# A change to a kernel

A Trainium2 kernel in raw Bass. Each change is traced through the code before it is run; then its result is given, and at the end why.

## The inputs

From the reference program:

~~~python
kernel_name = 'mk_flamingo_gated_d1_seqx_r8_8b3bd0'
~~~

The reference program's inputs, by name, type and shape:

~~~text
x: float32 [2, 256, 256]
ctx_512: float32 [2, 512, 64]
g_xattn: float32 [1]
g_ffn: float32 [1]
L0_xattn_Wq: float32 [256, 256]
L0_xattn_Wkv_expand: float32 [512, 64]
L0_xattn_Wout: float32 [256, 256]
L0_ffn_router_weight: float32 [64, 256]
L0_ffn_gate_up_proj: float32 [64, 256, 192]
L0_ffn_down_proj: float32 [64, 96, 256]
~~~

## The kernel

This version passes the check below. Parts that the changes do not touch are left out, as marked.

~~~python
from contextlib import ExitStack
import concourse.bass as bass
from concourse import mybir
ALU = mybir.AluOpType
ACT = mybir.ActivationFunctionType
AX = mybir.AxisListType
F32 = mybir.dt.float32
BF16 = mybir.dt.bfloat16
F16 = mybir.dt.float16
F32R = mybir.dt.float32r
U32 = mybir.dt.uint32
P = 128
B, S, H = 2, 256, 256
NH, HD, L = 16, 16, 64
E, I, TOPK, CAP = 64, 96, 8, 128
TILES = B * S // P
QT = S // P
# ... lines 18 to 20 left out
QUADS = B * NH // 4
# ... lines 22 to 24 left out
WORK = 4352
XW = H + E
Y_RING = 4
XE_RING = 5
XE_SEMS = 8
# ... lines 30 to 32 left out
NO_TOKEN = TILES * P
NO_ROW = EARLY * CAP
CHUNK = 4
ROUTES = ((0, 1), (2,), (3,))
ROWS = GATHERED * TOPK
RANKS = TILES * TOPK
SINGLES = 9
FIRST_FOUND = 5
FAR = 1024
MAGIC = float(3 << 22)
NOT_CHOSEN = -1e30
# ... lines 44 to 48 left out
def flamingo_moe(nc, x, ctx_kv, g_xattn, g_ffn, wq, wkv, wout, router, gate_up, down, out):
    with ExitStack() as stack:
        def sb(name, shape, dt=F32):
            return stack.enter_context(nc.sbuf_tensor(name, shape, dt))
        def sem(name):
            return stack.enter_context(nc.semaphore(name))
        scores = stack.enter_context(nc.psum_tensor("scores", [P, 4, 512], F32))
        bank = [scores[:, j, :] for j in range(4)]
        bank += [stack.enter_context(nc.psum_tensor(f"bank{i}", [P, 512], F32)) for i in range(4, 8)]
        xn2_dram = nc.dram_tensor("xn2_dram", (TILES * P + 1, XW), F32, kind="Internal").ap()
        ye_dram = nc.dram_tensor("ye_dram", (EARLY * CAP + 1, H), F32, kind="Internal").ap()
        gate_w = sb("gate_w", [P, E, KC * 2 * I])
        down_all = sb("down_all", [P, E, H])
        x_sb = sb("x_sb", [P, TILES, H])
        xn = sb("xn", [P, TILES, H])
# ... lines 64 to 69 left out
        earlier = sb("earlier", [P, P], BF16)
# ... lines 71 to 74 left out
        gates = sb("gates", [P, 2])
        parity = sb("parity", [P, 2])
        minus_one = sb("minus_one", [P, 2])
# ... lines 78 to 83 stand in the diff
        logvar = sb("logvar", [P, TILES])
        rstd = sb("rstd", [P, TILES])
        negtop = sb("negtop", [P, TILES])
        rmean = sb("rmean", [P, 1])
        sum8 = sb("sum8", [P, TILES])
        exp8 = sb("exp8", [P, TILES, TOPK])
        share = sb("share", [P, TILES])
        place1 = sb("place1", [P, TILES, E])
        slot_token = sb("slot_token", [P, E], U32)
        row8 = sb("row8", [P, ROWS], U32)
        rT = sb("rT", [P, KC, E])
        expert_far = sb("expert_far", [P, E])
        xe = sb("xe", [P, XE_RING, XW])
        scatter = [sb(f"scatter{b}", [P, TILES * P], F32R) for b in range(2)]
        y_high = [sb(f"y_high{b}", [P, H], F32R) for b in range(2)]
        y_low = [sb(f"y_low{b}", [P, H], F32R) for b in range(2)]
        work = sb("work", [P, WORK])
        def carver(tensor, words):
            used = [0]
            def take(n, dt=F32, parts=P):
                a = tensor[0:parts, used[0]:used[0] + n]
                used[0] += n
                assert used[0] <= words
                return a if dt == F32 else a.bitcast(dt)
            return take
        down_w, zero_row = down_all[0:I], down_all[I:I + 1].rearrange("p e h -> p (e h)")[:, 0:XW]
        reserved = gate_w[:, RESERVED:E, :].rearrange("p e n -> p (e n)")
        reserved_words = (E - RESERVED) * KC * 2 * I
        take = carver(reserved, reserved_words)
# ... lines 113 to 122 left out
        take = carver(reserved, reserved_words)
        take(reserved_words - RANK_CHUNKS * CHUNK * KC * 2 * I)
        rank_expert = take(RANKS * E // 2, F16).rearrange("p (r e) -> p r e", e=E)
        rank_place = [take(TOPK * CAP // 2, F16).rearrange("p (k s) -> p k s", s=CAP) for _ in range(TILES)]
        take = carver(xe[:].rearrange("p r n -> p (r n)"), XE_RING * XW)
        wq_sb = take(KC * H).rearrange("p (o i) -> p o i", o=KC)
        wout_sb = take(KC * H).rearrange("p (o i) -> p o i", o=KC)
        tops = take(2 * QT * P).rearrange("p (y t c) -> p y t c", y=2, t=QT)
        take = carver(work, WORK)
        woT = take(GROUPS * H).rearrange("p (g n) -> p g n", g=GROUPS)
        attT = take(GROUPS * S).rearrange("p (g t) -> p g t", g=GROUPS)
        rden = take(S)
        x1T = take(QT * KC * P).rearrange("p (t k n) -> p t k n", t=QT, k=KC)
        router_sb = take(H, parts=E)
        shifted = [take(S) for _ in range(2)]
        take = carver(work, WORK)
        onehot = [take(TILES * P // 2, F16).rearrange("p (t s) -> p t s", t=TILES) for _ in range(2)]
        y_sb = [take(H) for _ in range(Y_RING)]
# ... lines 141 to 145 left out
        rp = take(TILES * E).rearrange("p (t e) -> p t e", t=TILES)
        rp2 = take(TILES * E).rearrange("p (t e) -> p t e", t=TILES)
        far = take(TILES * E).rearrange("p (t e) -> p t e", t=TILES)
        rselb = take(TILES * E // 2, BF16).rearrange("p (t e) -> p t e", t=TILES)
        top = take(RANKS).rearrange("p (t k) -> p t k", t=TILES)
        far8 = take(RANKS)
# ... lines 152 to 157 stand in the diff
        def xe_of(e):
            if e < XE_RING:
                return xe[:, e, :], 0
            if e < XE_SEMS:
                at = (e - XE_RING) * XW
                return xn[:].rearrange("p t h -> p (t h)")[:, at:at + XW], 0
            at = (e - XE_SEMS) * XW
            return used_gates[:, at:at + XW], used_up(at + XW)
        def weight_of(e):
            return xe_of(e)[0][:, H + e:H + e + 1]
        def row_of(c):
            at = (E - XE_SEMS) * XW + c * H
            return used_gates[:, at:at + H], used_up(at + H)
        def y_bank(e):
            return bank[0 if e % 2 else 2]
        x_in = [sem(f"x_in{b}") for b in range(B)]
        wq_in, ctx_in, wkv_in, wout_in, router_in, gates_in = (
            sem(n) for n in ("wq_in", "ctx_in", "wkv_in", "wout_in", "router_in", "gates_in"))
        gate_w_in, down_w_in = sem("gate_w_in"), sem("down_w_in")
        gate_w_late_in = [sem(f"gate_w_late_in{c}") for c in range((E - RESERVED) // CHUNK)]
        ident_built, eps_built, consts, warm_built = sem("ident_built"), sem("eps_built"), sem("consts"), sem("warm_built")
        parity_built, v_zeroed, k_act, k_dve = sem("parity_built"), sem("v_zeroed"), sem("k_act"), sem("k_dve")
        wkv_turned, ctx_turned, wq_turned, router_turned, wout_turned, xn_turned = (
            sem(n) for n in ("wkv_turned", "ctx_turned", "wq_turned", "router_turned", "wout_turned", "xn_turned"))
        wqT_done, wkvT_done, ctxT_done, woT_done, rT_done = (
            sem(n) for n in ("wqT_done", "wkvT_done", "ctxT_done", "woT_done", "rT_done"))
        xn_done, xnT_act, xnT_dve = sem("xn_done"), sem("xnT_act"), sem("xnT_dve")
        var_done, log_done, rstd_done = sem("var_done"), sem("log_done"), sem("rstd_done")
        k_mm, v_mm, v_done = sem("k_mm"), sem("v_mm"), sem("v_done")
        q_mm, q_act, q_dve = sem("q_mm"), sem("q_act"), sem("q_dve")
        scored, topped, tops_turned, shifted_done = (sem(n) for n in ("scored", "topped", "tops_turned", "shifted_done"))
        scored_again, exped, causal, pv_done = (sem(n) for n in ("scored_again", "exped", "causal", "pv_done"))
        router_centred = sem("router_centred")
        den_logged, rden_done = sem("den_logged"), sem("rden_done")
# ... lines 192 to 197 stand in the diff
        onehot_done, slots_mm, slots_done, rows_ready = (
            sem(n) for n in ("onehot_done", "slots_mm", "slots_done", "rows_ready"))
        places_known, distances, ranked_act, ranked_done, ranked_mm, all_slots = (
            sem(n) for n in ("places_known", "distances", "ranked_act", "ranked_done", "ranked_mm", "all_slots"))
        xe_in = [sem(f"xe_in{i}") for i in range(XE_SEMS)]
        xe_turned, xeT_done, gu_mm, silu_done, hid_done, hid_turned, hT_done, y_mm, y_done = (
            sem(n) for n in ("xe_turned", "xeT_done", "gu_mm", "silu_done", "hid_done", "hid_turned",
                             "hT_done", "y_mm", "y_done"))
        y_out = [sem(f"y_out{i}") for i in range(Y_RING)]
        y_high_done, y_low_done, scatter_done, scattered = (
            sem(n) for n in ("y_high_done", "y_low_done", "scatter_done", "scattered"))
        zero_built, zero_stored = sem("zero_built"), sem("zero_stored")
        row_in = [sem(f"row_in{c}") for c in range(ROWS)]
        shared_done, out_act, out_dve, stored = sem("shared_done"), sem("out_act"), sem("out_dve"), sem("stored")
        dve_step = sem("dve_step")
# ... lines 213 to 217 left out
        def turned_tops_in(i):
            return bank[4 if i == 0 else 7 if i < QUADS - 1 else 0]
# ... lines 220 to 225 left out
            return (bank[7], bank[7], bank[2])[n]
        def turned_in(n):
            return (bank[7], bank[3], bank[4])[n]
# ... lines 229 to 235 stand in the diff
            return spread_in(e) + 2
        def halves(b):
            return b[:].rearrange("p (g t) -> p g t", g=GROUPS)
        block = stack.enter_context(nc.Block())
        @block.sync
        def _(sp):
            def load_x(b):
                sp.dma_start(x_sb[:, QT * b:QT * b + QT, :], x_tiles[:, QT * b:QT * b + QT, :]).then_inc(x_in[b], 16)
            load_x(0)
            sp.dma_start(wq_sb, wq.rearrange("(o p) i -> p o i", p=P)).then_inc(wq_in, 16)
            load_x(1)
            sp.dma_start(wout_sb, wout.rearrange("(o p) i -> p o i", p=P)).then_inc(wout_in, 16)
            sp.dma_start(router_sb, router).then_inc(router_in, 16)
            sp.wait_ge(x_in[0], 16)
            sp.wait_ge(wkv_in, 16)
            sp.wait_ge(ctx_in, 32)
            sp.wait_ge(wq_in, 16)
            sp.wait_ge(x_in[1], 16)
            def load_gate(e, n, signal):
                sp.dma_start(gate_w[:, e:e + n, :].rearrange("p e (c f) -> p e c f", c=KC),
                             gate_up[e:e + n].rearrange("e (c p) f -> p e c f", c=KC)).then_inc(signal, 16)
            for e in range(0, E, CHUNK):
                if e < RESERVED:
                    load_gate(e, CHUNK, gate_w_in)
                sp.dma_start(down_w[:, e:e + CHUNK, :],
                             down[e:e + CHUNK].rearrange("e i h -> i e h")).then_inc(down_w_in, 16)
            sp.wait_ge(zero_built, 1)
# ... lines 263 to 275 stand in the diff
            for e in range(EARLY):
                sp.wait_ge(y_done, e + 1)
                sp.dma_start(ye_dram[e * CAP:e * CAP + CAP, :], y_sb[e % Y_RING]).then_inc(y_out[e % Y_RING], 16)
                late = RESERVED + e - LATE_FROM
                if RESERVED <= late < E:
                    if late == E - RANK_CHUNKS * CHUNK:
                        sp.wait_ge(all_slots, 1)
                    load_gate(late, 1, gate_w_late_in[(late - RESERVED) // CHUNK])
            sp.wait_ge(out_act, 1)
            sp.dma_start(out_tiles[:, 0, :], xn[:, 0, :]).then_inc(stored, 16)
            sp.wait_ge(out_dve, 1)
            sp.dma_start(out_tiles[:, SHARED, :], xn[:, SHARED, :]).then_inc(stored, 16)
            sp.wait_ge(stored, 16 * TILES)
        @block.gpsimd
        def _(pool):
# ... lines 291 to 315 left out
            def count_up(out, pattern, base, per_partition):
                const(pool.iota(out, pattern=pattern, base=base, channel_multiplier=per_partition,
                                allow_small_or_imprecise_dtypes=True))
# ... lines 319 to 324 stand in the diff
            pool.wait_ge(consts, n_consts[0])
            pool.memset(zero_row, 0.0).then_inc(zero_built, 1)
            pool.wait_ge(zero_built, 1)
# ... lines 328 to 334 stand in the diff
            for i in range(QUADS):
                causal_probs(i)
            last_token, last_row = pool.to_reg(NO_TOKEN), pool.to_reg(NO_ROW)
            for t in ROUTES[0]:
# ... lines 339 to 344 stand in the diff
                rows, free_after = xe_of(e)
                if e < SINGLES:
                    pool.wait_ge(slots_done, e + 1)
# ... lines 348 to 351 left out
                if e >= SINGLES:
                    pool.wait_ge(gu_mm, max(free_after, e - LEAD - (e - SINGLES) // GAIN))
                pool.indirect_dma_start(
                    out=rows, out_offset=None, in_=xn2_dram,
                    in_offset=bass.IndirectOffsetOnAxis(ap=slot_token[:, e:e + 1], axis=0),
                    bounds_check=last_token, oob_is_err=False).then_inc(xe_in[e % XE_SEMS], 16)
# ... lines 358 to 360 left out
            for c in range(ROWS):
                rows, free_after = row_of(c)
                pool.wait_ge(gu_mm, max(free_after, min(E, ROWS_FROM + 2 * c // 3)))
                pool.indirect_dma_start(
                    out=rows, out_offset=None, in_=ye_dram,
                    in_offset=bass.IndirectOffsetOnAxis(ap=row8[:, c:c + 1], axis=0),
                    bounds_check=last_row, oob_is_err=False).then_inc(row_in[c], 16)
        @block.tensor
        def _(pe):
# ... lines 370 to 374 left out
            def stay_warm(b, times):
                for _ in range(times):
                    nc.tensor.matmul(b[:], warm[:], warm[:].unsqueeze(1).broadcast_to([P, 4, P]), start=True, stop=True)
# ... lines 378 to 392 left out
            def score(i):
# ... lines 394 to 399 left out
                for qt, cols in enumerate((slice(0, P), slice(P, 3 * P))):
                    for j in range(4):
                        rows, at = slice(HP * j, HP * j + HP), b * S
# ... lines 403 to 407 left out
            def turn_tops(i):
                pe.wait_ge(topped, 2 * i + 2)
                turn_blocks([(tops[:, i % 2, t, :], turned_tops_in(i)[:, t * P:t * P + P]) for t in range(QT)], tops_turned)
            def score_again(i, p):
                b, g, y = quad_of(i)
                pe.wait_ge(shifted_done, i + 1)
                if i or p:
                    pe.wait_ge(exped, 4 * i + 2 * p)
                for kt, cols in enumerate((slice(0, 2 * P), slice(2 * P, 3 * P))):
                    for j in (2 * p, 2 * p + 1):
                        rows, at = slice(HP * j, HP * j + HP), b * S
                        last = nc.tensor.matmul(bank[4 + j % 2][:, cols], kT[rows, y, g, at + kt * P:at + kt * P + P],
                                                shifted[i % 2][rows, kt * P:S], start=(kt == 0), stop=True,
                                                skip_group_check=True)
                        if kt:
# ... lines 423 to 432 stand in the diff
                        last = nc.tensor.matmul(bank[6][HP * j:HP * j + HP, den * S + kt * P:den * S + S], weights,
                                                probT[i % 2][:, j, kt * 2 * P:2 * P + kt * P],
                                                start=(y == 0 and kt == 0 and den == 0),
                                                stop=(y == 1 and kt == 1), skip_group_check=True)
                if kt:
                    last.then_inc(pv_done, 1)
            def project(n):
                pe.wait_ge(attT_done, GROUPS * (1 if n == 0 else B))
                for c, t in enumerate(ROUTES[n]):
                    for g in range(GROUPS):
                        last = nc.tensor.matmul(projected_in(n)[:, c * H:c * H + H], attT[:, g, t % QT * P:t % QT * P + P],
                                                woT[:, g, :], start=(g == 0), stop=(g == GROUPS - 1))
                last.then_inc(projected, 1)
            def turn_x1(n):
                pe.wait_ge(x1_done, n + 1)
                turn_blocks([(x_sb[:, t, k * P:k * P + P], turned_in(n)[:, (c * KC + k) * P:(c * KC + k + 1) * P])
                             for c, t in enumerate(ROUTES[n]) for k in range(KC)], x1_turned)
            def logits(n):
                pe.wait_ge(x1T_done, n + 1)
                for t in ROUTES[n]:
                    for k in range(KC):
                        last = nc.tensor.matmul(logits_of(t), x1T[:, t % QT, k, :], rT[:, k, :],
                                                start=(k == 0), stop=(k == KC - 1))
                last.then_inc(logits_done, 1)
            def count(n):
                pe.wait_ge(selected, n + 1)
                for c, t in enumerate(ROUTES[n]):
                    for q in range(t + 1):
                        last = nc.tensor.matmul(counts_of(n)[:, c, :], earlier[:] if q == t else ones[:],
                                                rselb[:, q, :], start=(q == 0), stop=(q == t))
                last.then_inc(counted, 1)
# ... lines 464 to 477 left out
            pe.wait_ge(xn_done, QT)
# ... lines 479 to 494 left out
            for i in range(QUADS):
# ... lines 496 to 523 left out
                if i == 0:
# ... lines 525 to 531 left out
                    stay_warm(bank[6], 4)
                elif i == 1:
                    for g in range(GROUPS):
                        queries(g, 1, bank[7][:, g * S:g * S + S])
                elif i == 2:
                    values_in(1, bank[7])
                elif i == 3:
# ... lines 539 to 541 left out
                elif i == 4:
# ... lines 543 to 545 left out
                elif i == 5:
                    project(0)
                elif i == 6:
                    turn_x1(0)
                elif i == 7:
                    stay_warm(bank[3], 3)
                    count(0)
                if i:
                    attend(i - 1, 0)
                score_again(i, 1)
                if i:
# ... lines 557 to 579 stand in the diff
                pe.wait_ge(onehot_done, e + 1)
                if e:
                    pe.wait_ge(slots_done, e)
                for t in range(TILES):
                    last = nc.tensor.matmul(bank[0][:, 0:1], onehot[e % 2][:, t, :], ids16[:, t:t + 1],
                                            start=(t == 0), stop=(t == TILES - 1))
                last.then_inc(slots_mm, 1)
            def find_ranked(t):
                if t == 0:
                    pe.wait_ge(ranked_act, 1)
                else:
                    pe.wait_ge(ranked_done, t)
# ... lines 592 to 598 stand in the diff
                if e:
                    pe.wait_ge(xeT_done, e)
                rows = xe_of(e)[0][:, 0:H].rearrange("s (c p) -> s c p", c=KC)
# ... lines 602 to 614 left out
            def scatter_of(e):
# ... lines 616 to 618 left out
                for t in range(SHARED if e < EARLY else TILES):
                    first = t >= SHARED and e == EARLY
                    for part in (0, 1):
                        last = nc.tensor.matmul(bank[6 + t // 2][:, t % 2 * H:t % 2 * H + H],
                                                scatter[e % 2][:, t * P:t * P + P], (y_high, y_low)[part][e % 2][:],
                                                start=(first and t % 2 == 0 and part == 0),
                                                stop=(e == E - 1 and part == 1), skip_group_check=True)
                    if e == E - 1 and t == SHARED - 1:
                        last.then_inc(shared_done, 1)
                last.then_inc(scattered, 1)
            def down_of(e):
                pe.wait_ge(hT_done, e + 1)
                if e >= 2:
                    pe.wait_ge(y_done, e - 1)
                elif e == 1:
                    pe.wait_ge(slots_done, SINGLES)
                nc.tensor.matmul(y_bank(e)[:, 0:H], hT[e % 2], down_w[:, e, :], start=True, stop=True).then_inc(y_mm, 1)
            def turn_hidden(e):
                pe.wait_ge(hid_done, e + 1)
# ... lines 638 to 647 stand in the diff
                if 0 <= s < E:
# ... lines 649 to 658 stand in the diff
                            pe.wait_ge(all_slots, 1)
                        scatter_of(e)
                if 0 <= s - 2 < E:
# ... lines 662 to 667 stand in the diff
        def _(act):
            copy = nc.scalar.copy
            act.dma_start(wkv_sb, wkv.rearrange("(p r) l -> p r l", r=4)).then_inc(wkv_in, 16)
            for b in range(B):
                act.dma_start(ctx_sb[:, QT * b:QT * b + QT, :],
                              ctx_kv[b, 0:S, :].rearrange("(p t) l -> p t l", t=QT)).then_inc(ctx_in, 16)
            nc.scalar.preload_act_table_set("natural_log_exp_and_others")
            def spread(n, tiles):
                act.wait_ge(eps_built, 1)
                act.wait_ge(var_done, n + 1)
                nc.scalar.activation(logvar[:, tiles], mv[:, tiles, 1], ACT.Ln, bias=eps[:]).then_inc(log_done, 1)
                act.wait_ge(log_done, n + 1)
                nc.scalar.activation(rstd[:, tiles], logvar[:, tiles], ACT.Exp, scale=-0.5).then_inc(rstd_done, 1)
            def keys(y, b):
                nc.scalar.activation(kT[:, y, :, b * S:b * S + S], halves(bank[5 + b]), ACT.Identity,
                                     bias=minus_one[:, y:y + 1], scale=parity[:, y:y + 1]).then_inc(k_act, 1)
            def keep_values(b, a):
                v_in = a[:].rearrange("p (t h d) -> p t h d", t=QT, d=HD)
                for y in range(2):
                    copy(v_sb[:, QT * b:QT * b + QT, y::2, y * HD:y * HD + HD], v_in[:, :, y::2, :]).then_inc(v_done, 1)
            def queries(y, b, into, a):
                nc.scalar.activation(into, a, ACT.Copy, scale=parity[:, y:y + 1]).then_inc(q_act, 1)
# ... lines 690 to 693 left out
            spread(0, slice(0, QT))
            act.wait_ge(wq_turned, 1)
            nc.scalar.activation(wqT.rearrange("p k n -> p (k n)"), bank[4][:], ACT.Copy,
                                 scale=float(HD) ** -0.5).then_inc(wqT_done, 1)
# ... lines 698 to 712 left out
            def exps(i, p):
                if i >= 2 and p == 0:
                    act.wait_ge(pv_done, i - 1)
                for j in (2 * p, 2 * p + 1):
                    act.wait_ge(scored_again, 4 * i + j + 1)
                    nc.scalar.activation(probT[i % 2][:, j, :], bank[4 + j % 2][:, 0:3 * P], ACT.Exp).then_inc(exped, 1)
            def invert_sums(pair):
                act.wait_ge(pv_done, 2 * pair + 2)
                if pair:
                    act.wait_ge(attT_done, pair)
                nc.scalar.activation(rden, bank[6][:, S:2 * S], ACT.Ln).then_inc(den_logged, 1)
                act.wait_ge(den_logged, pair + 1)
                nc.scalar.activation(rden, rden, ACT.Exp, scale=-1.0).then_inc(rden_done, 1)
            def keep_x1T(n):
                act.wait_ge(x1_turned, n + 1)
                tiles = slice(0, QT) if n == 0 else slice(n - 1, n)
                wide = len(ROUTES[n]) * KC * P
                copy(x1T[:, tiles].rearrange("p t k n -> p (t k n)"), turned_in(n)[:, 0:wide]).then_inc(x1T_done, 1)
            def exp_logits(n):
# ... lines 732 to 738 stand in the diff
            for i in range(QUADS):
                if i >= 3 and i % 2:
                    invert_sums(i // 2 - 1)
                if i == 6:
                    spread(2, slice(0, QT))
# ... lines 744 to 747 left out
                elif i == 1:
# ... lines 749 to 751 left out
                elif i == 2:
                    act.wait_ge(v_mm, 2)
                    keep_values(1, bank[7])
                elif i == 3:
# ... lines 756 to 758 left out
                    nc.scalar.activation(tgates[:], gates[:], ACT.Exp, scale=2.0).then_inc(gates_exped, 1)
                elif i == 4:
                    act.wait_ge(router_turned, 1)
                    copy(rT[:].rearrange("p k n -> p (k n)"), bank[7][:, 0:KC * E]).then_inc(rT_done, 1)
                elif i == 6:
                    keep_x1T(0)
# ... lines 765 to 784 stand in the diff
                    act.wait_ge(xe_turned, e + 1)
                    if e >= 2:
                        act.wait_ge(gu_mm, e - 1)
                    copy(xeT[e % 2].rearrange("p k t -> p (k t)"), bank[1][:, 0:KC * P]).then_inc(xeT_done, 1)
                if 0 <= s < E:
# ... lines 790 to 793 left out
                    nc.scalar.activation(sil[e % 2], bank[3 + e % 2][:, 0:I], ACT.Silu).then_inc(silu_done, 1)
                if 0 <= s - 2 < E:
# ... lines 796 to 800 left out
                    nc.scalar.activation(y_sb[e % Y_RING], y_bank(e)[:, 0:H], ACT.Copy,
                                         scale=weight_of(e)).then_inc(y_done, 1)
# ... lines 803 to 809 left out
            for t in range(SHARED):
                copy(xn[:, t, :], bank[6][:, t * H:t * H + H]).then_inc(out_act, 1)
            act.wait_ge(out_act, 2)
            act.dma_start(out_tiles[:, 1, :], xn[:, 1, :]).then_inc(stored, 16)
            act.wait_ge(out_dve, 2)
            act.dma_start(out_tiles[:, SHARED + 1, :], xn[:, SHARED + 1, :]).then_inc(stored, 16)
        @block.vector
        def _(dve):
            v = nc.vector
            steps = [0]
            def then(ins):
                steps[0] += 1
                ins.then_inc(dve_step, 1)
                dve.wait_ge(dve_step, steps[0])
# ... lines 824 to 837 left out
            def moments(tiles):
                for t in tiles:
                    last = v.bn_stats(stats[:, t, :], x_sb[:, t, :])
                then(last)
                for t in tiles:
                    last = v.bn_aggr(mv[:, t, :], stats[:, t, :])
                last.then_inc(var_done, 1)
            def normalise(n, tiles, signal):
                dve.wait_ge(rstd_done, n + 1)
                for t in tiles:
                    v.tensor_scalar(xn[:, t, :], x_sb[:, t, :], mv[:, t, 0:1], rstd[:, t:t + 1],
                                    ALU.subtract, ALU.mult).then_inc(signal, 1)
# ... lines 850 to 864 left out
            def normalise_values(pair):
# ... lines 866 to 868 left out
                v.tensor_tensor(attT[:, pair % GROUPS, :], bank[6][:, 0:S], rden, ALU.mult).then_inc(attT_done, 1)
# ... lines 870 to 877 left out
            def queries(g, a):
                v.tensor_scalar(qT[:, 0, g, 0:S], a, parity[:, 0:1], None, ALU.mult).then_inc(q_dve, 1)
            def keys(y, b):
                v.tensor_scalar(kT[:, y, :, b * S:b * S + S], halves(bank[5 + b]), parity[:, y:y + 1],
                                minus_one[:, y:y + 1], ALU.mult, ALU.add).then_inc(k_dve, 1)
# ... lines 883 to 886 left out
            normalise(1, range(QT, TILES), xn_done)
# ... lines 888 to 890 left out
            def open_gates():
                dve.wait_ge(gates_exped, 1)
                then(v.tensor_scalar(tgates[:], tgates[:], 1.0, None, ALU.add))
                then(v.reciprocal(tgates[:], tgates[:]))
                v.tensor_scalar(tgates[:], tgates[:], -2.0, 1.0, ALU.mult, ALU.add).then_inc(tanh_done, 1)
            def centre_router():
                dve.wait_ge(router_in, 16)
                then(v.tensor_reduce(rmean[0:E], router_sb, AX.X, ALU.add))
                then(v.tensor_scalar(rmean[0:E], rmean[0:E], 1.0 / H, None, ALU.mult))
                v.tensor_scalar(router_sb, router_sb, rmean[0:E], None, ALU.subtract).then_inc(router_centred, 1)
            def residual(n):
                dve.wait_ge(tanh_done, 1)
                dve.wait_ge(projected, n + 1)
                for c, t in enumerate(ROUTES[n]):
# ... lines 905 to 932 stand in the diff
                tiles = tiles_of(n)
                dve.wait_ge(selected, n + 1)
                then(v.tensor_tensor(far[:, tiles, :], rselb[:, tiles, :],
                                     expert_far[:].unsqueeze(1).broadcast_to([P, len(ROUTES[n]), E]), ALU.mult))
            def place(n):
                tiles = tiles_of(n)
                dve.wait_ge(counted, n + 1)
                v.scalar_tensor_tensor(out=place1[:, tiles, :], in0=counts_of(n), scalar=1.0, in1=rselb[:, tiles, :],
                                       op0=ALU.add, op1=ALU.mult).then_inc(placed, 1)
            def rank_experts(b):
                tiles, ranks = slice(QT * b, QT * b + QT), slice(QT * b * TOPK, QT * (b + 1) * TOPK)
                dve.wait_ge(placed, 1 if b == 0 else len(ROUTES))
                then(v.tensor_tensor(far[:, tiles, :], far[:, tiles, :], place1[:, tiles, :], ALU.subtract))
                for t in range(QT * b, QT * b + QT):
                    last = v.max(far8[:, t * TOPK:t * TOPK + TOPK], far[:, t, :])
                then(last)
                then(v.tensor_scalar(up8[:, ranks], far8[:, ranks], 1.0 / FAR, 0.2495, ALU.mult, ALU.add))
                then(v.tensor_scalar(up8[:, ranks], up8[:, ranks], MAGIC, -MAGIC, ALU.add, ALU.add))
                v.scalar_tensor_tensor(out=place8[:, ranks], in0=up8[:, ranks], scalar=float(FAR),
                                       in1=far8[:, ranks], op0=ALU.mult, op1=ALU.subtract).then_inc(places_known, 1)
                dve.wait_ge(places_known, b + 1)
            def mark_experts(b, part):
                t = QT * b + part
                ranks = slice(t * TOPK, t * TOPK + TOPK)
                then(v.tensor_tensor(rank_expert[:, ranks, :], expert_up[:].unsqueeze(1).broadcast_to([P, TOPK, E]),
                                     up8[:, ranks].unsqueeze(2).broadcast_to([P, TOPK, E]), ALU.is_equal))
                then(v.tensor_scalar(rank_expert[:, ranks, :], rank_expert[:, ranks, :], ids[:, t:t + 1], None, ALU.mult))
# ... lines 960 to 963 left out
            def read_ranked():
                dve.wait_ge(ranked_mm, TILES)
                v.tensor_scalar(slot_token[:, SINGLES:E], bank[7][:, TILES * E + SINGLES:TILES * E + E],
                                float(NO_TOKEN), None, ALU.add).then_inc(all_slots, 1)
            def find_rows():
                up, place_in = up8[:, SHARED * TOPK:RANKS], place8[:, SHARED * TOPK:RANKS]
                past, row = past8[:, 0:ROWS], far8[:, SHARED * TOPK:RANKS]
                v.tensor_scalar(past, place_in, float(CAP), float(NO_ROW), ALU.is_gt, ALU.mult)
                then(v.scalar_tensor_tensor(out=row, in0=up, scalar=-float(CAP), in1=place_in, op0=ALU.mult, op1=ALU.add))
                then(v.scalar_tensor_tensor(out=row, in0=row, scalar=float(E * CAP - 1), in1=past,
                                            op0=ALU.add, op1=ALU.max))
                v.tensor_scalar(row8[:], row, float(NO_ROW), None, ALU.min).then_inc(rows_ready, 1)
            def add_row(c):
                t = SHARED + c // TOPK
                dve.wait_ge(row_in[c], 16)
                then(v.tensor_tensor(x_sb[:, t, :], x_sb[:, t, :], row_of(c)[0], ALU.add))
            for i in range(QUADS):
# ... lines 981 to 984 left out
                if i == 6:
                    normalise(2, ROUTES[0], xn2_done)
                if i >= 3 and i % 2:
                    normalise_values(i // 2 - 1)
                if i + 1 < QUADS:
                    find_tops(i + 1)
                if i == 2:
                    centre_router()
                if i == 4:
# ... lines 994 to 1022 stand in the diff
                for t in range(TILES):
                    last = v.tensor_scalar(onehot[e % 2][:, t, :], slot1[:], place1[:, t, e:e + 1], None, ALU.is_equal)
                last.then_inc(onehot_done, 1)
            def read_slots(e):
                dve.wait_ge(slots_mm, e + 1)
                v.tensor_scalar(slot_token[:, e:e + 1], bank[0][:, 0:1], float(NO_TOKEN), None,
                                ALU.add).then_inc(slots_done, 1)
            dve.wait_ge(placed, len(ROUTES))
            def hide(e):
                dve.wait_ge(silu_done, e + 1)
                if e >= 2:
                    dve.wait_ge(hid_turned, e - 1)
                v.tensor_tensor(hid[e % 2], sil[e % 2], bank[3 + e % 2][:, I:2 * I], ALU.mult).then_inc(hid_done, 1)
            for e in range(FIRST_FOUND):
# ... lines 1037 to 1065 stand in the diff
                elif s == 20:
                    find_rows()
                for e in range(E):
# ... lines 1069 to 1075 left out
                    dve.wait_ge(y_done, e + 1)
                    v.tensor_copy(y_high[e % 2][:], y_sb[e % Y_RING]).then_inc(y_high_done, 1)
                    dve.wait_ge(y_high_done, e + 1)
                    v.tensor_tensor(y_low[e % 2][:], y_sb[e % Y_RING], y_high[e % 2][:].bitcast(F32),
                                    ALU.subtract).then_inc(y_low_done, 1)
# ... lines 1081 to 1084 left out
            for t in range(SHARED, TILES):
                v.tensor_tensor(xn[:, t, :], bank[6 + t // 2][:, t % 2 * H:t % 2 * H + H], x_sb[:, t, :],
# ... lines 1087 to 1089 left out
_OUTS = [((B, S, H), 'float32')]
# ... lines 1091 to 1108 left out
~~~

## The check

Each version is built for the chip and then run in the instruction-level simulator with its race detector on. The run must end, and the outputs must be finite and agree with the reference within bounds. A version can fail by a data race, a semaphore race, a deadlock, NaN or inf, wrong values, a read of memory that it has not written, or a refusal by the build. The simulator fills memory that was never written with NaN and refuses most reads of bytes that still belong to an earlier tile.

## Change 1, to the kernel above

~~~diff
--- before.py
+++ after.py
@@ -78,6 +78,7 @@
         warm = sb("warm", [P, P], BF16)
         tgates = sb("tgates", [P, 2])
         eps = sb("eps", [P, 1])
+        no_token = sb("no_token", [P, 1], U32)
         one = sb("one", [P, 1])
         stats = sb("stats", [P, TILES, 6])
         mv = sb("mv", [P, TILES, 2])
@@ -152,6 +153,9 @@
         up8 = take(RANKS)
         place8 = take(RANKS)
         past8 = take(RANKS)
+        take = carver(work, WORK)
+        take(2048)
+        unread = take(XW)
         used_gates = gate_w[:].rearrange("p e n -> p (e n)")
         def used_up(word):
             return (word - 1) // (KC * 2 * I) + 1
@@ -192,6 +196,8 @@
         attT_done, projected, x1_done = (sem(n) for n in ("attT_done", "projected", "x1_done"))
         gates_exped, tanh_done = sem("gates_exped"), sem("tanh_done")
         xn2_done, xn2_stored, xn2_first_stored = sem("xn2_done"), sem("xn2_stored"), sem("xn2_first_stored")
+        unread_in, xn2_pool, weighted_pool = sem("unread_in"), sem("xn2_pool"), sem("weighted_pool")
+        summed, share_done = sem("summed"), sem("share_done")
         x1_turned, x1T_done, logits_done = sem("x1_turned"), sem("x1T_done"), sem("logits_done")
         top_done, logits_exped, selected, counted, placed, weighted = (
             sem(n) for n in ("top_done", "logits_exped", "selected", "counted", "placed", "weighted"))
@@ -229,7 +235,7 @@
         def tiles_of(n):
             return slice(ROUTES[n][0], ROUTES[n][-1] + 1)
         def found_in(s):
-            return {0: (5,), 1: (6,), 2: (7, 8)}.get(s, ())
+            return (FIRST_FOUND + s - 1,) if 1 <= s <= SINGLES - FIRST_FOUND else ()
         def spread_in(e):
             return e + (4 if e < 8 else 3 if e < 16 else 2)
         def scattered_in(e):
@@ -263,13 +269,16 @@
             sp.dma_start(xn2_dram[NO_TOKEN:NO_TOKEN + 1, :], zero_row).then_inc(zero_stored, 16)
             sp.dma_start(ye_dram[NO_ROW:NO_ROW + 1, :], zero_row[:, 0:H]).then_inc(zero_stored, 16)
             def store_weights(n):
-                sp.wait_ge(weighted, n + 1)
+                if n == 0:
+                    sp.wait_ge(weighted, 1)
+                else:
+                    sp.wait_ge(weighted_pool, n)
                 tiles = tiles_of(n)
                 sp.dma_start(xn2_dram[tiles.start * P:tiles.stop * P, H:XW].rearrange("(t p) e -> p t e", p=P),
                              rp[:, tiles, :]).then_inc(xn2_stored, 16)
             store_weights(0)
             for t in range(QT, TILES):
-                sp.wait_ge(xn2_done, t + 1)
+                sp.wait_ge(xn2_pool, t - QT + 1)
                 sp.dma_start(xn2_dram[t * P:t * P + P, 0:H], xn[:, t, :]).then_inc(xn2_stored, 16)
             store_weights(1)
             store_weights(2)
@@ -319,6 +328,7 @@
             count_up(slot1[:], [[1, P]], 1, 0)
             count_up(ids[:], [[P, TILES]], -NO_TOKEN, 1)
             count_up(ids16[:], [[P, TILES]], -NO_TOKEN, 1)
+            count_up(no_token[:], [[0, 1]], NO_TOKEN, 0)
             count_up(tokens[:], [[1, TILES * P]], 0, 0)
             count_up(expert_up[:], [[-1, E]], E, 0)
             count_up(expert_far[:], [[-FAR, E]], E * FAR, 0)
@@ -328,7 +338,7 @@
             def causal_probs(i):
                 for p in range(2):
                     pool.wait_ge(exped, 4 * i + 2 * p + 2)
-                    for c in (0, 2):
+                    for c in (2, 0) if p == 0 else (0, 2):
                         part = probT[i % 2][:, 2 * p:2 * p + 2, c * P:c * P + P]
                         pool.affine_select(out=part, in_=part, compare_op=ALU.is_ge, fill=0.0, base=0,
                                            pattern=[[0, 2], [1, P]], channel_multiplier=-1).then_inc(causal, 1)
@@ -339,6 +349,20 @@
                 pool.wait_ge(xn2_done, t + 1)
                 pool.dma_start(xn2_dram[t * P:t * P + P, 0:H], xn[:, t, :]).then_inc(xn2_first_stored, 16)
             pool.wait_ge(zero_stored, 32)
+            pool.indirect_dma_start(
+                out=unread, out_offset=None, in_=xn2_dram,
+                in_offset=bass.IndirectOffsetOnAxis(ap=no_token[:], axis=0),
+                bounds_check=last_token, oob_is_err=False).then_inc(unread_in, 16)
+            pool.wait_ge(rstd_done, 4)
+            for t in range(QT, TILES):
+                pool.tensor_scalar(xn[:, t, :], x_sb[:, t, :], mv[:, t, 0:1], rstd[:, t:t + 1],
+                                   ALU.subtract, ALU.mult).then_inc(xn2_pool, 1)
+            pool.wait_ge(share_done, 1)
+            for t in range(QT, TILES):
+                pool.wait_ge(logits_exped, t + 1)
+                pool.tensor_scalar(rp[:, t, :], rp[:, t, :], share[:, t:t + 1], tgates[:, 1:2],
+                                   ALU.mult, ALU.mult).then_inc(weighted_pool, 1)
+            pool.wait_ge(unread_in, 16)
             pool.wait_ge(xn2_first_stored, 16 * QT)
             pool.wait_ge(xn2_stored, 16 * (QT + len(ROUTES)))
             for e in range(E):
@@ -423,10 +447,9 @@
                             last.then_inc(scored_again, 1)
             def attend(i, kt):
                 b, g, y = quad_of(i)
-                if kt == 0:
-                    pe.wait_ge(causal, 4 * i + 4)
-                    if y == 0 and i:
-                        pe.wait_ge(attT_done, i // 2)
+                pe.wait_ge(causal, 4 * i + 3 + kt)
+                if kt == 0 and y == 0 and i:
+                    pe.wait_ge(attT_done, i // 2)
                 for den in (0, 1):
                     for j in range(4):
                         weights = ones_of[:, y, :] if den else v_sb[:, QT * b + kt, 8 * g + 2 * j + y, :]
@@ -557,23 +580,24 @@
                     attend(i - 1, 1)
                 if i == 6:
                     logits(0)
-            stay_warm(bank[3], 8)
+            stay_warm(bank[3], 4)
             attend(QUADS - 1, 0)
             attend(QUADS - 1, 1)
             stay_warm(bank[3], 6)
             project(1)
             project(2)
-            pe.wait_ge(exped, 4 * QUADS)
-            stay_warm(bank[5], 6)
             turn_x1(1)
+            stay_warm(bank[1], 2)
+            turn_x1(2)
             logits(1)
-            turn_x1(2)
+            stay_warm(bank[1], 2)
             logits(2)
-            for n in (1, 2):
-                count(n)
+            stay_warm(bank[1], 3)
+            count(1)
             for t in range(SHARED):
                 nc.tensor.matmul(bank[6][:, t * H:t * H + H], ident[:], x_sb[:, t, :], start=(t == 0), stop=False,
                                  skip_group_check=True)
+            count(2)
             pe.wait_ge(gate_w_in, 16 * (RESERVED // CHUNK))
             pe.wait_ge(down_w_in, 16 * (E // CHUNK))
             def find_slots(e):
@@ -592,7 +616,7 @@
                 for k in range(TOPK):
                     r = t * TOPK + k
                     last = nc.tensor.matmul(bank[7][:, TILES * E:TILES * E + E], rank_place[t][:, k, :],
-                                            rank_expert[:, r, :], start=(r == 0), stop=(r == RANKS - 1))
+                                            rank_expert[:, r, :], start=(t == 1 and k == 0), stop=(r == RANKS - 1))
                 last.then_inc(ranked_mm, 1)
             def turn_rows(e):
                 pe.wait_ge(xe_in[e % XE_SEMS], 16 * (e // XE_SEMS) + 16)
@@ -638,10 +662,13 @@
                 if e:
                     pe.wait_ge(hT_done, e)
                 nc.tensor.transpose(bank[5][0:I, 0:P], hid[e % 2], ident[:]).then_inc(hid_turned, 1)
-            stay_warm(bank[0], 5)
+            find_ranked(1)
+            stay_warm(bank[1], 2)
             for e in range(FIRST_FOUND):
                 find_slots(e)
-                stay_warm(bank[4], 2)
+                if e + 1 < FIRST_FOUND:
+                    stay_warm(bank[4], 2)
+            find_ranked(0)
             for s in range(-1, E + 4):
                 if s + 1 < E and s:
                     turn_rows(s + 1)
@@ -649,10 +676,6 @@
                     gate_up_of(s)
                 if s == 0:
                     turn_rows(s + 1)
-                for e in found_in(s):
-                    find_slots(e)
-                if s in (1, 3, 4, 5):
-                    find_ranked((1, 3, 4, 5).index(s))
                 for e in range(E):
                     if scattered_in(e) == s and s < E:
                         if e == EARLY:
@@ -662,6 +685,10 @@
                     down_of(s - 2)
                 if 0 <= s - 1 < E:
                     turn_hidden(s - 1)
+                for e in found_in(s):
+                    find_slots(e)
+                if s in (4, 5):
+                    find_ranked(s - 2)
                 if s >= E:
                     scatter_of(s - 4)
         @block.scalar
@@ -732,7 +759,7 @@
                 act.wait_ge(top_done, n + 1)
                 for t in ROUTES[n]:
                     nc.scalar.activation(exp8[:, t, :], top[:, t, :], ACT.Exp, bias=negtop[:, t:t + 1],
-                                         scale=rstd[:, t:t + 1], accum_out=sum8[:, t:t + 1])
+                                         scale=rstd[:, t:t + 1], accum_out=sum8[:, t:t + 1]).then_inc(summed, 1)
                 for t in ROUTES[n]:
                     nc.scalar.activation(rp[:, t, :], logits_of(t), ACT.Exp, bias=negtop[:, t:t + 1],
                                          scale=rstd[:, t:t + 1]).then_inc(logits_exped, 1)
@@ -765,20 +792,20 @@
                 elif i == 7:
                     exp_logits(0)
                 exps(i, 1)
+            invert_sums(QUADS // 2 - 1)
+            for n in (1, 2):
+                keep_x1T(n)
+            spread(3, slice(QT, TILES))
+            for n in (1, 2):
+                exp_logits(n)
+            nc.scalar.preload_act_table(ACT.Silu)
             act.wait_ge(places_known, 1)
             act.wait_ge(consts, n_consts[0])
             for k in range(TOPK):
                 nc.scalar.activation(rank_place[0][:, k, :], slot1[:], ACT.Abs, bias=place8[:, k:k + 1],
                                      scale=-1.0).then_inc(distances, 1)
-            invert_sums(QUADS // 2 - 1)
             act.wait_ge(distances, TOPK)
             nc.scalar.activation(rank_place[0], rank_place[0], ACT.Relu, bias=one[:], scale=-1.0).then_inc(ranked_act, 1)
-            for n in (1, 2):
-                keep_x1T(n)
-                spread(2 + n, tiles_of(n))
-            for n in (1, 2):
-                exp_logits(n)
-            nc.scalar.preload_act_table(ACT.Silu)
             for s in range(-1, E + 3):
                 if s + 1 < E:
                     e = s + 1
@@ -905,28 +932,27 @@
                     last = v.scalar_tensor_tensor(out=x_sb[:, t, :], in0=projected_in(n)[:, c * H:c * H + H],
                                                   scalar=tgates[:, 0:1], in1=x_sb[:, t, :], op0=ALU.mult, op1=ALU.add)
                 last.then_inc(x1_done, 1)
-            def spread_of(n):
+            def spread_of(n, tiles):
                 dve.wait_ge(x1_done, n + 1)
-                moments(ROUTES[n])
+                moments(tiles)
             def choose(n):
                 dve.wait_ge(logits_done, n + 1)
                 tiles = tiles_of(n)
                 for t in ROUTES[n]:
                     last = v.max(top[:, t, :], logits_of(t))
                 then(last)
+                dve.wait_ge(rstd_done, min(n, 1) + 3)
+                for t in ROUTES[n]:
+                    last = v.tensor_scalar(negtop[:, t:t + 1], top[:, t, 0:1], rstd[:, t:t + 1], -1.0, ALU.mult, ALU.mult)
+                last.then_inc(top_done, 1)
                 for t in ROUTES[n]:
                     last = v.match_replace(rp2[:, t, :], top[:, t, :], logits_of(t), NOT_CHOSEN)
                 then(last)
                 v.tensor_scalar(rselb[:, tiles, :], rp2[:, tiles, :], NOT_CHOSEN, None, ALU.is_le).then_inc(selected, 1)
-                dve.wait_ge(rstd_done, n + 3)
-                for t in ROUTES[n]:
-                    last = v.tensor_scalar(negtop[:, t:t + 1], top[:, t, 0:1], rstd[:, t:t + 1], -1.0, ALU.mult, ALU.mult)
-                last.then_inc(top_done, 1)
-            def weigh(n):
-                tiles = tiles_of(n)
-                dve.wait_ge(logits_exped, tiles.stop)
-                then(v.reciprocal(share[:, tiles], sum8[:, tiles]))
-                for t in ROUTES[n]:
+            def weigh():
+                dve.wait_ge(logits_exped, QT)
+                then(v.reciprocal(share[:, 0:QT], sum8[:, 0:QT]))
+                for t in ROUTES[0]:
                     last = v.tensor_scalar(rp[:, t, :], rp[:, t, :], share[:, t:t + 1], tgates[:, 1:2], ALU.mult, ALU.mult)
                 last.then_inc(weighted, 1)
             def count_far(n):
@@ -994,29 +1020,27 @@
                     open_gates()
                 if i == 5:
                     residual(0)
-                    spread_of(0)
+                    spread_of(0, ROUTES[0])
                 if i == 7:
                     dve.wait_ge(consts, n_consts[0])
                     choose(0)
                     count_far(0)
                     place(0)
-                    weigh(0)
+                    weigh()
                     rank_experts(0)
                     mark_experts(0, 0)
                     mark_experts(0, 1)
             normalise_values(QUADS // 2 - 1)
             mark_places(1)
             residual(1)
-            spread_of(1)
             residual(2)
+            spread_of(2, range(QT, TILES))
             choose(1)
-            spread_of(2)
-            normalise(3, ROUTES[1], xn2_done)
             choose(2)
-            normalise(4, ROUTES[2], xn2_done)
-            for n in (1, 2):
-                place(n)
-                weigh(n)
+            place(1)
+            dve.wait_ge(summed, TILES)
+            v.reciprocal(share[:, QT:TILES], sum8[:, QT:TILES]).then_inc(share_done, 1)
+            place(2)
             def mark_slots(e):
                 if e >= 2:
                     dve.wait_ge(slots_mm, e - 1)
@@ -1037,29 +1061,29 @@
                 mark_slots(e)
                 if e != 1:
                     read_slots(max(e - 1, 0))
+            read_slots(FIRST_FOUND - 1)
             for n in (1, 2):
                 count_far(n)
             rank_experts(1)
-            read_slots(FIRST_FOUND - 1)
             for s in range(E + 3):
                 if s < E:
                     hide(s)
                 if s == 0:
                     mark_slots(5)
                     mark_slots(6)
+                elif s == 1:
                     read_slots(5)
-                elif s == 1:
+                    mark_slots(7)
+                    mark_experts(1, 0)
+                elif s == 2:
                     read_slots(6)
-                    mark_slots(7)
                     mark_slots(8)
-                elif s == 2:
+                    mark_experts(1, 1)
+                elif s == 3:
                     read_slots(7)
-                    read_slots(8)
-                    mark_experts(1, 0)
-                elif s == 3:
-                    mark_experts(1, 1)
                     mark_places(2)
                 elif s == 4:
+                    read_slots(8)
                     mark_places(3)
                 elif s == 5:
                     read_ranked()
~~~

### Trace

1. The diff, hunk by hunk.
- New SBUF tile `no_token` [128,1] U32.
- New view `unread` = `work[2048:2368]`.
- New semaphores `unread_in`, `xn2_pool`, `weighted_pool`, `summed`, `share_done`.
- `found_in(s)` goes from 0:(5), 1:(6), 2:(7,8) to s=1..4 giving 5, 6, 7, 8.
- SP: the stores of weights and of `xn` tiles 2, 3 wait on the Pool semaphores.
- Pool: a `no_token` iota, a new `causal` order, a gather into `unread`, `tensor_scalar` on `xn` and `rp` tiles 2, 3.
- PE: `attend` waits for `4*i+3+kt`; the tail is reordered, with warm-ups on bank 1; the `exped` wait is removed; the start flag of `find_ranked` moves to t=1; `find_ranked(1)` and `(0)` go before the loop, `(2)`, `(3)` to s=4, 5; `find_slots` moves behind `down_of` and `turn_hidden`.
- Act: `summed` increments; one `spread(3)`; the distances move to the end.
- DVE: `negtop` earlier, `weigh` for tiles 0, 1 only, the read, mark and rank schedule shifted.

2. `unread` against `work`. First layout, with 8 quads over two batches and two y, so GROUPS=2: woT 0..512, attT ..1024, rden ..1280, x1T ..1792, router ..2048, shifted ..2560. The gather thus overwrites `shifted[0]` and 64 words of `shifted[1]`. Are PE reads still pending? Pool has passed `pool.wait_ge(exped, 4 * i + 2 * p + 2)` with i=7, p=1, that is 32, and each exp follows its `scored_again`. All the reads are over. In the second layout the overlapped words lie in lines left out. `rp` is written at i==7 while `shifted` is live, which suggests it sits higher; its exact address is not printed.

3. `no_token` is written by `count_up`, which is counted in `consts`, and Pool waits `n_consts[0]` before the gather. Row 512 is stored before `zero_stored` 32. The writer precedes the reader.

4. Pool arithmetic. `rstd_done` reaches 4 at `spread(3)`, whose `var_done` 4 comes from `spread_of(2, range(QT, TILES))`. `xn2_pool` goes 1, 2 and SP waits 1, 2. For `rp`, Pool waits `share_done` 1 and `logits_exped` 3, 4; `weighted_pool` goes 1, 2 and `store_weights(1)`, `(2)` wait 1, 2. All operands are SBUF, which Pool may use. The counts agree.

5. `causal`. With p=0 the order is c=2, 0; with p=1 it is 0, 2. Counts after quad i: 4i+1 (p0,c2), +2 (p0,c0), +3 (p1,c0), +4 (p1,c2). `attend(i,0)` reads columns 0..256, so it needs c=0 of both pairs, reached at +3. `attend(i,1)` reads c=2 and waits +4. But do Pool increments come in order? Each Q7 core takes its instructions in order and an instruction completes when all eight have finished, so +3 covers the first three.

6. Removed `exped` 32 wait. `turn_x1(2)` writes bank 4, which Act reads in exps. It waits `x1_done` 3, which follows `projected` 3, `attT_done`, `pv_done` 8 and `causal` 32, and that last needed `exped` 32. The removed wait is implied.

7. `find_ranked(1)` first. It waits `ranked_done` 1, from `mark_places(1)`, and starts bank 7. Do logits or counts still being read by Act or DVE share bank 7? The definitions of `logits_of` and `counts_of` are left out, so this stays undecided. The flag itself is consistent: t=1, k=0 is the first matmul, and r=31 the last.

8. The slot search, with the loops run by hand. Before the loop, `find_slots(0..4)` run and DVE does `read_slots(0..4)`, giving `slots_done` 5. PE trips:
- s=0: gate_up(0), turn_rows(1); `found_in(0)` is empty.
- s=1: gate_up(1), turn_hidden(0), then find_slots(5).
- s=2: gate_up(2), down_of(0), turn_hidden(1), find_slots(6).
- s=3: turn_rows(4), gate_up(3), down_of(1), turn_hidden(2), find_slots(7).
- s=4: down_of(2), turn_hidden(3), find_slots(8).

9. Does `down_of` at s=3 depend on the searches behind it? Its code is unchanged: `elif e == 1:` / `pe.wait_ge(slots_done, SINGLES)`, with SINGLES = 9. It protects bank 0, since `y_bank(1)` is bank 0 and the slot results are read from there. `slots_done` is incremented once per `read_slots(e)`, each of which first waits `slots_mm` e+1.

10. At s=3 PE has issued find_slots(0..6), so `slots_mm` is at most 7 and `slots_done` at most 7. DVE reaches `read_slots(6)` at its s=2 and `read_slots(7)` at s=3, which waits `slots_mm` 8. That comes from find_slots(7), behind `down_of(1)` on PE. PE waits for 9, DVE can give at most 7 until PE moves on. Each engine takes its queue in program order, and the PE reorder window only advances LDWEIGHTS, as the Trainium skill says of TensorE.

11. Could another increment lift `slots_done`? `read_ranked` increments `all_slots`, not `slots_done`, and no other printed line adds to it. In the old order find_slots(7) and (8) ran at s=2, before `down_of(1)` at s=3, and the wait was met. The new `found_in` moves 7 and 8 to s=3 and s=4, behind it. The cycle is closed on every schedule.

12. Remaining place: the DVE reads against `mark_slots`. `mark_slots(8)` at s=2 waits `slots_mm` 7, which find_slots(6) at PE s=2 gives. Nothing hangs there earlier.

13. Weighing. The possible bank 7 overlap rests on lines left out. The wait of `down_of(1)` for nine slot reads, two of whose matmuls stand behind it on the same queue, is certain. The forecast is that PE stops at s=3, DVE stops at `read_slots(7)`, and the run ends in deadlock.

Verdict before the run: it deadlocks (chance of passing: 3 in 100).

### Result

The version failed with a data race.

~~~text
PsumBankConflict: PSUM bank conflict (core 0): Activation READ(bank7) and the earlier DVE READ(bank7) both use PSUM bank 7, partitions 0-31, and nothing orders them: the earlier instruction is DVE instruction #89 and engine Activation is only synchronized with DVE instructions through #87.
Prior Instruction I-3813 : DVE MatchReplace out=[dt.float32@work_set+3136:[[4352, 128], [1, 64]]] in=[dt.float32@work_set+3720:[[4352, 128], [1, 8]], dt.float32@bank7_set+64:[[512, 128], [1, 64]]] imm_value=-1e+30  update:S[dve_step]++1
Current Instruction I-2798 : ACT Activation out=[dt.float32@work_set+2816:[[4352, 128], [1, 64]]] in=[dt.float32@bank7_set:[[512, 128], [1, 64]], dt.float32@negtop_set:[[4, 128], [1, 1]], dt.float32@rstd_set:[[4, 128], [1, 1]], 0] func=ActivationFunctionType.Exp  update:S[logits_exped]++1
~~~

## Trying a fix

The message sets DVE #89, `match_replace` reading bank 7 at offset 64, against the Activation Exp reading bank 7 at offset 0 into work 2816; Activation is synchronized only through DVE #87. Both are reads, yet two engines may not share a bank and quadrant unordered. `exp_logits` waits only for `top_done`; the change moved the `negtop` loop carrying it ahead of `match_replace`, so Act may start while DVE still reads logits. The signal must again follow those reads, for every n, and can still precede `rselb`. Steps 9 to 11 hold too: `down_of(1)` waits for nine reads, with searches 7 and 8 behind it. Bank 0 must stay free until search 8 is read, so expert 1 takes bank 2 and expert 3 carries the wait.

~~~diff
--- before.py
+++ after.py
@@ -174,5 +174,5 @@
             return used_gates[:, at:at + H], used_up(at + H)
         def y_bank(e):
-            return bank[0 if e % 2 else 2]
+            return bank[0 if e % 2 and e > 1 else 2]
         x_in = [sem(f"x_in{b}") for b in range(B)]
         wq_in, ctx_in, wkv_in, wout_in, router_in, gates_in = (
@@ -653,7 +653,9 @@
             def down_of(e):
                 pe.wait_ge(hT_done, e + 1)
-                if e >= 2:
+                if e >= 3:
                     pe.wait_ge(y_done, e - 1)
-                elif e == 1:
+                elif e:
+                    pe.wait_ge(y_done, e)
+                if e == 3:
                     pe.wait_ge(slots_done, SINGLES)
                 nc.tensor.matmul(y_bank(e)[:, 0:H], hT[e % 2], down_w[:, e, :], start=True, stop=True).then_inc(y_mm, 1)
@@ -942,11 +944,11 @@
                     last = v.max(top[:, t, :], logits_of(t))
                 then(last)
+                for t in ROUTES[n]:
+                    last = v.match_replace(rp2[:, t, :], top[:, t, :], logits_of(t), NOT_CHOSEN)
+                then(last)
                 dve.wait_ge(rstd_done, min(n, 1) + 3)
                 for t in ROUTES[n]:
                     last = v.tensor_scalar(negtop[:, t:t + 1], top[:, t, 0:1], rstd[:, t:t + 1], -1.0, ALU.mult, ALU.mult)
                 last.then_inc(top_done, 1)
-                for t in ROUTES[n]:
-                    last = v.match_replace(rp2[:, t, :], top[:, t, :], logits_of(t), NOT_CHOSEN)
-                then(last)
                 v.tensor_scalar(rselb[:, tiles, :], rp2[:, tiles, :], NOT_CHOSEN, None, ALU.is_le).then_inc(selected, 1)
             def weigh():
~~~

`top_done` now follows the awaited `match_replace`, so Act cannot read the logits bank beside it. `down_of(1)` and `down_of(2)` wait for `y_done` 1 and 2 in bank 2. `down_of(3)` at PE s=5 waits for nine slot reads, whose last search stands at s=4 and last read at DVE s=4, so that cycle opens. The remaining risk is `find_ranked(1)` on bank 7 before the loop, or warm-ups on bank 1, if left-out count or logit placements share those banks. Chance of passing: 62 in 100.

The patched version passed the check.

The run bears out both mends together: the race at `choose` is gone and the run ends. The deadlock was never run by itself, so no run shows that the bank hunks were needed; the recount alone does. The patch cures, at a price: `Exp` no longer overlaps `match_replace`, and experts 0 to 2 take turns in bank 2. The left-out lines behind the forecast's bank 7 and bank 1 worry showed no conflict, and the patched version was not run on a chip.

## Why change 1 failed

The rule is one engine at a time per bank and quadrant, reads against reads included and whatever the columns; it comes from the message and from the Trainium skill's PSUM page. Before the change, `then(last)` after `match_replace` stood ahead of `last.then_inc(top_done, 1)`, so the signal covered every DVE read of those logits.

The second fault has its own rule: a wait may not stand on a queue ahead of work that its count needs. The old `found_in` put searches 7 and 8 ahead of `down_of(1)`.

A chip could be harmed by the first fault too, where the two reads overlap in time: that page measured ScalarE-read with VectorE-read raising `PSUM_COLLISION`, mostly with wrong data. By the code, the second would hang it.

The trace in hindsight. No step examined `choose`. Step 1 recorded "`negtop` earlier", and no later step asked what `top_done` had been protecting. The printed `act.wait_ge(top_done, n + 1)` and `logits_of(t)` on both engines would have shown it. Step 7 considered bank 7 only for `find_ranked(1)`.

Steps 9 to 11 hold on recount, but the race at `choose(0)` comes earlier and ended the run first. Step 13 took the deadlock for the first failure, which is the error. The patched version lacks that cycle: `y_bank(1)` is bank 2, and the `SINGLES` wait sits at `e == 3`, at s=5, behind `find_slots(8)` at s=4.

To carry over. When a semaphore increment moves ahead of instructions on its engine, list the PSUM accesses, reads and writes, left behind it and the waiter's own PSUM accesses. Two engines that access one bank and quadrant with nothing to order them conflict, even if both only read and even at different columns.
